# A change to a kernel

A Trainium2 kernel in raw Bass. Each change is traced through the code before it is run; then its result is given, and at the end why.

## The inputs

From the reference program:

~~~python
kernel_name = 'mk_hybrid_d1_jaxref_r8_71bbf6'
~~~

The reference program's inputs, by name, type and shape:

~~~text
L0_attn_a_in_features: float32 [8, 512, 128]
L0_attn_a_w_q: float32 [1024, 128]
L0_attn_a_w_k: float32 [1024, 128]
L0_attn_a_w_v: float32 [1024, 128]
L0_attn_a_w_o: float32 [128, 1024]
L0_attn_b_Wq: float32 [16, 128, 64]
L0_attn_b_Wk: float32 [16, 128, 64]
L0_attn_b_Wv: float32 [16, 128, 64]
L0_attn_b_Wo: float32 [1024, 128]
L0_attn_b_gamma: float32 [128]
L0_attn_b_beta: float32 [128]
L0_ffn_Win: float32 [128, 64]
L0_ffn_bin_: float32 [64]
L0_ffn_W1: float32 [64, 16]
L0_ffn_b1: float32 [64, 16]
L0_ffn_W2: float32 [64, 16]
L0_ffn_b2: float32 [64]
L0_ffn_Wout: float32 [64, 128]
L0_ffn_bout: float32 [128]
~~~

## The kernel

This version passes the check below. Parts that the changes do not touch are left out, as marked.

~~~python
from contextlib import ExitStack
import concourse.bass as bass
from concourse import mybir
F32 = mybir.dt.float32
F32R = mybir.dt.float32r
F16 = mybir.dt.float16
BF16 = mybir.dt.bfloat16
ALU = mybir.AluOpType
ACT = mybir.ActivationFunctionType
AX = mybir.AxisListType
P = 128
MASKED = -3.0e38
LN_EPS = 1e-5
LN_B_EPS = 1e-3
TINY = 1e-30
UNIT_ROWS = [(0, 1), (2,), (3,)]
NU = len(UNIT_ROWS)
PAIR_AT = {0: 0, 1: 128, 2: 0, 3: 0}
def unit_blocks(u):
    return [(i, j) for i in UNIT_ROWS[u] for j in range(i + 1)]
def hybrid_kernel(nc, x_in, a_wq, a_wk, a_wv, a_wo, b_wq, b_wk, b_wv, b_wo, gamma, beta,
                  f_win, f_bin, f_w1, f_b1, f_w2, f_b2, f_wout, f_bout, out):
    B, S, D = x_in.shape
    H, _, E = b_wq.shape
    O = a_wq.shape[0]
    M, INNER = f_w1.shape
    QB = S // P
    NT = B * QB
    OC = O // P
    HP = H // 2
    PAIRS = B * HP
    J = INNER // 2
    SLOTS = 2 * HP
    assert D == P and S == 4 * P and 2 * E == P and 2 * M == P and H * E == O
    with ExitStack() as ctx:
        def sb(name, shape, dt=F32):
            return ctx.enter_context(nc.sbuf_tensor(name, shape, dt))
        sems = {}
        def sem(name):
            if name not in sems:
                sems[name] = ctx.enter_context(nc.semaphore(name))
            return sems[name]
        def wait(eng, name, count):
            if isinstance(count, int) and count <= 0:
                return
            eng.wait_ge(sem(name), count)
        wide = [ctx.enter_context(nc.psum_tensor(f"wide{i}", [P, 2, 512], F32)) for i in range(2)]
        bank = [wide[0][:, 0, :], wide[0][:, 1, :], wide[1][:, 0, :], wide[1][:, 1, :]]
        bank += [ctx.enter_context(nc.psum_tensor(f"bank{i}", [P, 512], F32))[:, :] for i in range(4, 8)]
# ... lines 50 to 61 left out
        JA = J - 2
# ... lines 63 to 73 left out
        wv_b_lo = sb("wv_b_lo", [P, O], F32R)
        wo_up = sb("wo_up", [P, HP, P])
        largest = sb("largest", [P, 1])
        largest_all = sb("largest_all", [P, 1])
        scale_up = sb("scale_up", [P, 1])
        scale_down = sb("scale_down", [P, 1])
        x_sb = sb("x_sb", [P, NT, P])
        y_res = sb("y_res", [P, NT, P])
        xt_hi = sb("xt_hi", [P, B * S], F32R)
        xt_lo = sb("xt_lo", [P, B * S], F32R)
# ... lines 84 to 86 left out
        at_p_t = [prob_hl[u][:, 0:1024].bitcast(F32) for u in range(NU)]
        around = ExitStack()
        def around_heads(name, shape, dt=F32):
            return around.enter_context(nc.sbuf_tensor(name, shape, dt))
        at_x = around_heads("at_x", [P, S])
        at_g = around_heads("at_g", [P, S])
        at_v = around_heads("at_v", [P, 2, S])
        ffn_x = around_heads("ffn_x", [P, S])
        around.close()
        prob_t = [sb(f"prob_t{u}", [P, 16, P], F16) for u in range(NU)]
        q_sb = [sb(f"q_sb{k}", [P, S]) for k in range(2)]
        k_sb = [sb(f"k_sb{k}", [P, S]) for k in range(2)]
# ... lines 99 to 101 left out
        ffn_g = sb("ffn_g", [P, S])
        def split_product(pe, dst, lhs_hi, lhs_lo, rhs_hi, rhs_lo, start=True, stop=True):
            pe.matmul(dst, lhs_hi, rhs_hi, start=start, stop=False)
            pe.matmul(dst, lhs_hi, rhs_lo, start=False, stop=False)
            return pe.matmul(dst, lhs_lo, rhs_hi, start=False, stop=stop)
        def scores(pe, dst, u):
            for i in UNIT_ROWS[u]:
                c, n = PAIR_AT[i], (i + 1) * P
                pe.matmul(dst[:, c:c + n], at_g[:, i * P:(i + 1) * P], at_x[:, 0:n], start=(i == UNIT_ROWS[u][0]),
                          stop=False)
            for i in UNIT_ROWS[u]:
                c = PAIR_AT[i] + i * P
                last = pe.matmul(dst[:, c:c + P], ident_bf[:, :], mask_bf[:, :], start=False,
                                 stop=(i == UNIT_ROWS[u][-1]))
            return last
        def row_maxima(dve, src, u, neg_max):
            for i in UNIT_ROWS[u]:
                c = PAIR_AT[i]
                last = dve.tensor_reduce(neg_max[:, i:i + 1], src[:, c:c + (i + 1) * P], AX.X, ALU.max,
                                         negate=True)
            return last
        def exponentials(act, src, u, neg_max, sums):
            for i in UNIT_ROWS[u]:
                c, n = PAIR_AT[i], (i + 1) * P
                last = act.activation(prob[u][:, c:c + n], src[:, c:c + n], ACT.Exp,
                                      bias=neg_max[:, i:i + 1], accum_out=sums[:, i:i + 1])
            return last
        def transposes(pe, dst, src, n):
            for k in range(n):
                last = pe.transpose(dst[:, k * P:(k + 1) * P], src[:, k * P:(k + 1) * P], ident[:, :])
            return last
        def weighted_values(pe, u, v):
            for k, (i, j) in enumerate(unit_blocks(u)):
                last = pe.matmul(UO[:, i * P:(i + 1) * P], at_p_t[u][:, k * P:(k + 1) * P], v[:, j * P:(j + 1) * P],
                                 start=(j == 0), stop=(j == i))
            return last
        def prepare_loads_scalar(act):
            for k, (dst, src) in enumerate(a_loads):
                act.dma_start(dst, src).then_inc(sem(LOADED_QK_A if k < 2 else LOADED_A), 16)
        def load_tokens(sp, *bs):
            for b in bs:
                sp.dma_start(x_sb[:, seq(b), :], x_tiles[:, seq(b), :]).then_inc(sem(f"x_in{b}"), 16)
        def prepare_loads_sync(sp):
            load_tokens(sp, 0)
# ... lines 146 to 157 left out
        def prepare_gpsimd(pool):
# ... lines 159 to 161 left out
            for m, value in ((rs_power, -0.5), (minus_one, -1.0), (ln_eps, LN_EPS), (ln_b_eps, LN_B_EPS)):
                pool.memset(m[:, :], value).then_inc(sem("const_0"), 1)
            pool.memset(b2_2[:, :], 0.0).then_inc(sem("b2_zeroed"), 1)
            pool.wait_ge(sem("const_0"), 7)
            for m in (ident, ident_bf):
                pool.affine_select(out=m[:, :], in_=m[:, :], compare_op=ALU.not_equal, fill=1.0, base=0,
                                   pattern=[[-1, P]], channel_multiplier=1).then_inc(sem("consts"), 1)
            pool.affine_select(out=mask_bf[:, :], in_=mask_bf[:, :], compare_op=ALU.is_ge, fill=MASKED, base=0,
                               pattern=[[-1, P]], channel_multiplier=1).then_inc(sem("consts"), 1)
            pool.wait_ge(sem("const_0"), 7)
            front_gpsimd(pool, -2)
            front_gpsimd(pool, -1)
        def scale_gpsimd(pool):
            pool.wait_ge(sem("largest"), 1)
            pool.partition_all_reduce(largest_all[:, :], largest[:, :], P, bass.bass_isa.ReduceOp.max)\
                .then_inc(sem("largest_all"), 1)
        def prepare_tensor(pe):
            pe.wait_ge(sem("consts"), 3)
            attn_turn_tensor(pe, 0)
            pe.wait_ge(sem(LOADED_QK_A), 2 * 16)
            for c in range(OC):
                last = pe.matmul(bank[0][:, 0:P], wq_a[:, c, :], wk_a[:, c, :], start=(c == 0), stop=(c == OC - 1))
            last.then_inc(sem("qk_a_ps"), 1)
            pe.wait_ge(sem("qk_a"), 1)
            attn_g_tensor(pe, 0)
            pe.wait_ge(sem(LOADED_A), 2 * 16)
            for c in range(OC):
                last = pe.transpose(bank[1 + c // 4][:, (c % 4) * P:(c % 4 + 1) * P], wo_a[:, c * P:(c + 1) * P],
                                    ident[:, :])
                if c % 4 == 3:
                    last.then_inc(sem("wo_a_t_ps"), 1)
            pe.wait_ge(sem("wo_a_t"), 2)
            for c in range(OC):
                last = pe.matmul(bank[7][:, 0:P], wv_a[:, c, :], wo_a_t[:, c, :], start=(c == 0), stop=(c == OC - 1))
            last.then_inc(sem("vo_a_ps"), 1)
            pe.wait_ge(sem("vo_a"), 1)
            attn_v_tensor(pe, 0)
        def prepare_scalar(act):
            attn_x_scalar(act, 0)
            act.wait_ge(sem("qk_a_ps"), 1)
            act.activation(qk_a[:, :], bank[0][:, 0:P], ACT.Copy, scale=float(O) ** -0.5).then_inc(sem("qk_a"), 1)
            attn_g_scalar(act, 0)
            act.wait_ge(sem("wo_a_t_ps"), 2)
            act.copy(wo_a_t[:, 4:8, :], bank[2][:, :]).then_inc(sem("wo_a_t"), 1)
            act.wait_ge(sem("vo_a_ps"), 1)
            act.copy(vo_a[:, :], bank[7][:, 0:P]).then_inc(sem("vo_a"), 1)
            attn_v_scalar(act, 0)
        def prepare_vector(dve):
            front_norm_vector(dve, 0)
            front_norm_vector(dve, 1)
            dve.wait_ge(sem("wo_a_t_ps"), 1)
            dve.tensor_copy(wo_a_t[:, 0:4, :], bank[1][:, :]).then_inc(sem("wo_a_t"), 1)
        def largest_vector(dve):
            dve.wait_ge(sem(LOADED_B), ALL_B)
            dve.tensor_reduce(largest[:, 0:1], wv_b[:, :, :], AX.XY, ALU.max, apply_absolute_value=True)\
                .then_inc(sem("largest"), 1)
        def split_weights_scalar(act):
            act.wait_ge(sem(LOADED_B), ALL_B)
            for w, parts in ((wq_b, wq_parts), (wk_b, wk_parts)):
                act.copy(parts[:, :, 0, :], w[:, :, :].rearrange("p (c h) e -> p c (h e)", h=2))\
                    .then_inc(sem("wqk_hi"), 1)
            act.wait_ge(sem("wv_b_scaled"), 1)
            act.copy(wv_b_hi[:, :], wv_b[:, :, :]).then_inc(sem("wv_b_hi"), 1)
        def scale_weights_vector(dve):
            dve.wait_ge(sem("largest_all"), 1)
            dve.tensor_scalar_max(scale_up[:, :], largest_all[:, :], TINY).then_inc(sem("scale_up"), 1)
            dve.wait_ge(sem("scale_up"), 1)
            dve.reciprocal(scale_down[:, :], scale_up[:, :]).then_inc(sem("scale_down"), 1)
            dve.wait_ge(sem("scale_down"), 1)
            dve.tensor_scalar(wv_b[:, :, :], wv_b[:, :, :], scale_down[:, 0:1], None, ALU.mult)\
                .then_inc(sem("wv_b_scaled"), 1)
            dve.tensor_scalar(wo_up[:, :, :], wo_b[:, :, :], scale_up[:, 0:1], None, ALU.mult)\
                .then_inc(sem("wo_up"), 1)
        def split_weights_vector(dve):
            for k, (w, parts) in enumerate(((wq_b, wq_parts), (wk_b, wk_parts))):
                dve.wait_ge(sem("wqk_hi"), k + 1)
                dve.tensor_tensor(parts[:, :, 1, :], w[:, :, :].rearrange("p (c h) e -> p c (h e)", h=2),
                                  parts[:, :, 0, :].bitcast(F32), ALU.subtract).then_inc(sem("wqk_lo"), 1)
            dve.wait_ge(sem("wv_b_hi"), 1)
            dve.wait_ge(sem("wv_b_scaled"), 1)
            dve.tensor_tensor(wv_b_lo[:, :], wv_b[:, :, :].rearrange("p h e -> p (h e)"), wv_b_hi[:, :].bitcast(F32),
                              ALU.subtract).then_inc(sem("wv_b_lo"), 1)
        class Norm:
            def __init__(self, name, eps, applied=True):
                self.name, self.eps = name, eps
                self.stats = sb(f"{name}_stats", [P, QB, 6])
# ... lines 248 to 254 left out
            def tokens(self):
                return self.y[:, :, :].rearrange("p a d -> p (a d)")
        def norm_statistics(dve, norm, src, n):
            wait(dve, f"{norm.name}_mv", n)
            for i in range(QB):
                last = dve.bn_stats(norm.stats[:, i, :], src(i))
            last.then_inc(sem(f"{norm.name}_st"), 1)
            wait(dve, f"{norm.name}_y", n)
            wait(dve, f"{norm.name}_st", n + 1)
            dve.memset(norm.settle[:, 0:1], 0.0)
            for i in range(QB):
                last = dve.bn_aggr(norm.mean_var[:, i, :], norm.stats[:, i, :])
            last.then_inc(sem(f"{norm.name}_mv"), 1)
# ... lines 268 to 290 left out
        def seq(b):
            return bass.ds(b * QB, QB)
        def ffn_project_pe(pe, bk, n, before=()):
            wait(pe, f"fn_y", n + 1)
            for s, c in before:
                wait(pe, s, c)
            transposes(pe, bk, ffn_norm.tokens(), QB)\
                .then_inc(sem("f_xt_ps"), 1)
        def ffn_s_pe(pe, bk, n):
            wait(pe, "f_xt", n + 1)
            pe.matmul(bk[:, :], win2[:, :, :].rearrange("p a m -> p (a m)"), ffn_x[:, :], start=True, stop=True)\
                .then_inc(sem("f_s_ps"), 1)
        def ffn_out_pe(pe, bk, n):
            wait(pe, "f_relu", J * n + J)
            wait(pe, "f_add", JA * n + JA)
            for i in range(QB):
                t = slice(i * P, (i + 1) * P)
                pe.matmul(bk[:, t], ffn_g[:, t], wout2[:, :], start=True, stop=False)
                for j in range(JA, J):
                    last = pe.matmul(bk[:, t], ffn_relu[:, j % RELUS, t], w2_out[:, j - JA, :], start=False,
                                     stop=(j == J - 1))
            last.then_inc(sem("f_o_ps"), 1)
        def ffn_x_act(act, bk, n):
            wait(act, "f_xt_ps", n + 1)
            wait(act, "f_s_ps", n)
            act.copy(ffn_x[:, :], bk[:, :]).then_inc(sem("f_xt"), 1)
        def ffn_s_act(act, bk, n):
            wait(act, "f_s_ps", n + 1)
            wait(act, "f_relu", J * n)
            act.activation(ffn_s[:, :], bk[:, :], ACT.Identity, bias=bin_2[:, 0:1]).then_inc(sem("f_s"), 1)
        def ffn_relu_act(act, n, j):
            if j == 0:
                wait(act, "f_s", n + 1)
            if j >= RELUS:
                wait(act, "f_add", JA * n + j - RELUS + 1)
            elif (j + RELUS) >= JA:
                wait(act, "f_o_ps", n)
            else:
                wait(act, "f_add", JA * (n - 1) + j + RELUS + 1)
            act.activation(ffn_relu[:, j % RELUS, :], ffn_s[:, :], ACT.Relu, bias=b1_2[:, j:j + 1],
                           scale=w1_2[:, j:j + 1]).then_inc(sem("f_relu"), 1)
        def ffn_add_dve(dve, n, j):
            wait(dve, "f_relu", J * n + j + 1)
            if j == 0:
                wait(dve, "f_o_ps", n)
                dve.tensor_scalar(ffn_g[:, :], ffn_relu[:, 0, :], w2_2[:, 0:1], b2_2[:, 0:1], ALU.mult, ALU.add)\
                    .then_inc(sem("f_add"), 1)
            else:
                wait(dve, "f_add", JA * n + j)
                dve.scalar_tensor_tensor(out=ffn_g[:, :], in0=ffn_relu[:, j % RELUS, :], scalar=w2_2[:, j:j + 1],
                                         in1=ffn_g[:, :], op0=ALU.mult, op1=ALU.add)\
                    .then_inc(sem("f_add"), 1)
        def ffn_xb_pool(pool, n, x_written):
            wait(pool, "f_x2", n - 1)
            wait(pool, *x_written)
            pool.tensor_tensor(ffn_xb[:, n % 2 * QB:(n % 2 + 1) * QB, :], x_ffn[:, :, :], bout_sb[:, :].unsqueeze(1).broadcast_to([P, QB, P]), ALU.add)\
                .then_inc(sem("f_xb"), 1)
        def ffn_x_dve(dve, bk, n):
            wait(dve, "f_o_ps", n + 1)
            wait(dve, "f_xb", n + 1)
            dve.tensor_tensor(x_sb[:, seq(n), :], bk[:, :].rearrange("p (a d) -> p a d", d=P),
                              ffn_xb[:, n % 2 * QB:(n % 2 + 1) * QB, :], ALU.add)\
                .then_inc(sem("f_x2"), 1)
        at_norm = Norm("at", ln_eps)
        b_norm = Norm("bn", ln_eps)
# ... lines 356 to 358 left out
        SC, TR, GX, UO, FB = bank[0:3], bank[3:5], bank[5], bank[6], bank[7]
        def holds(step, first, last):
            return first <= step <= last
        def attn_turn_tensor(pe, b):
            wait(pe, "at_y", b + 1)
            transposes(pe, GX, at_norm.tokens(), QB).then_inc(sem("at_xt_ps"), 1)
        def attn_v_tensor(pe, b):
            wait(pe, "at_x", b + 1)
            wait(pe, "at_p", NU * (b - 1) + 1)
            for i in range(QB):
                last = pe.matmul(SC[0][:, i * P:(i + 1) * P], at_x[:, i * P:(i + 1) * P], vo_a[:, :],
                                 start=True, stop=True)
            last.then_inc(sem("at_v_ps"), 1)
        def attn_g_tensor(pe, b):
            wait(pe, "at_x", b + 1)
            pe.matmul(GX[:, :], qk_a[:, :], at_x[:, :], start=True, stop=True).then_inc(sem("at_g_ps"), 1)
        def attn_x_scalar(act, b):
            wait(act, "at_xt_ps", b + 1)
            wait(act, "at_s", NU * b)
            wait(act, "at_v_ps", b)
            act.copy(at_x[:, :], GX[:, :]).then_inc(sem("at_x"), 1)
        def attn_v_scalar(act, b):
            wait(act, "at_v_ps", b + 1)
            wait(act, "at_pv", NU * (b - 1))
            act.copy(at_v[:, b % 2, :], SC[0][:, :]).then_inc(sem("at_v"), 1)
        def attn_g_scalar(act, b):
            wait(act, "at_g_ps", b + 1)
            wait(act, "at_s", NU * b)
            act.copy(at_g[:, :], GX[:, :]).then_inc(sem("at_g"), 1)
        def front_norm_vector(dve, b):
            wait(dve, f"x_in{b}", 16)
            norm_statistics(dve, at_norm, lambda i: x_sb[:, b * QB + i, :], b)
        def front_parts(b):
            return (holds(b, -2, B - 3), holds(b, -1, B - 2), holds(b, 0, B - 1), holds(b, 1, B),
                    holds(b, 2, B + 1), holds(b, 3, B + 2))
        def front_tensor(pe, b):
            norm, attn_1, attn_2, ffn_1, ffn_2, turn = front_parts(b)
            if attn_2:
                wait(pe, "at_g", b + 1)
                wait(pe, "at_v", b + 1)
                for u in range(NU):
                    wait(pe, "at_p", NU * (b - 1) + u + 1)
                    if u == 2:
                        wait(pe, "f_s", b - 1)
                    scores(pe, SC[u], u).then_inc(sem("at_s"), 1)
            if attn_1:
                wait(pe, "at_g", b + 1)
                attn_turn_tensor(pe, b + 1)
            if turn:
                wait(pe, "bn_y", b - 2)
                wait(pe, "f_x2", b - 2)
                transposes(pe, FB, y_res[:, seq(b - 3), :].rearrange("p a d -> p (a d)"), QB)\
                    .then_inc(sem("bn_xt_ps"), 1)
            if attn_2:
                for u in range(NU):
                    wait(pe, "at_p", NU * b + u + 1)
                    wait(pe, "at_pt", NU * b + u - 1)
                    transposes(pe, TR[u % 2], prob[u], len(unit_blocks(u))).then_inc(sem("at_pt_ps"), 1)
            if attn_1:
                attn_g_tensor(pe, b + 1)
                attn_v_tensor(pe, b + 1)
            if ffn_1:
                ffn_project_pe(pe, SC[2], b - 1, before=[("at_p", NU * (b + 1)) if attn_2 else ("f_s", b - 1)])
            if attn_2:
                for u in range(NU):
                    wait(pe, "at_pt", NU * b + u + 1)
                    if u == 0:
                        wait(pe, "at_x2", b)
                    weighted_values(pe, u, at_v[:, b % 2, :]).then_inc(sem("at_pv"), 1)
            if ffn_1:
                ffn_s_pe(pe, SC[2], b - 1)
            if ffn_2:
                wait(pe, "bn_xt_lo", b - 2)
                ffn_out_pe(pe, FB, b - 2)
        def front_scalar(act, b):
            norm, attn_1, attn_2, ffn_1, ffn_2, turn = front_parts(b)
            def relus(*js):
                if ffn_2:
                    for j in js:
                        ffn_relu_act(act, b - 2, j)
            def turned(u):
                if attn_2:
                    wait(act, "at_pt_ps", NU * b + u + 1)
                    wait(act, "at_pv", NU * (b - 1) + u + 1)
                    w = len(unit_blocks(u)) * P
                    act.copy(at_p_t[u][:, 0:w], TR[u % 2][:, 0:w]).then_inc(sem("at_pt"), 1)
            for u in range(NU):
                relus(u)
                if attn_2:
                    wait(act, "at_m", NU * b + u + 1)
                    if u == 0:
                        wait(act, "at_rsum", b)
                    exponentials(act, SC[u], u, at_neg_max, at_sum).then_inc(sem("at_p"), 1)
            if attn_1:
                attn_x_scalar(act, b + 1)
            if turn:
                wait(act, "bn_xt_ps", b - 2)
                act.copy(xt_hi[:, (b - 3) * S:(b - 2) * S], FB[:, :]).then_inc(sem("bn_xt_hi"), 1)
            turned(0)
            relus(3)
            turned(1)
            turned(2)
            relus(4)
            if attn_1:
                attn_g_scalar(act, b + 1)
                attn_v_scalar(act, b + 1)
            relus(5)
            if ffn_1:
                ffn_x_act(act, SC[2], b - 1)
            relus(6, 7)
            if ffn_1:
                ffn_s_act(act, SC[2], b - 1)
        def front_vector(dve, b):
            norm, attn_1, attn_2, ffn_1, ffn_2, turn = front_parts(b)
            def adds(*js):
                if ffn_2:
                    for j in js:
                        if j < JA:
                            ffn_add_dve(dve, b - 2, j)
            if turn:
                ffn_x_dve(dve, FB, b - 3)
            for u in range(NU):
                if attn_2:
                    wait(dve, "at_s", NU * b + u + 1)
                    row_maxima(dve, SC[u], u, at_neg_max).then_inc(sem("at_m"), 1)
                if u == 0 and turn:
                    wait(dve, "f_x2", b - 2)
                    norm_statistics(dve, b_norm, lambda i: x_sb[:, (b - 3) * QB + i, :], b - 3)
                adds(u)
            adds(3)
            if turn:
                wait(dve, "bn_xt_hi", b - 2)
                dve.tensor_tensor(xt_lo[:, (b - 3) * S:(b - 2) * S], FB[:, :],
                                  xt_hi[:, (b - 3) * S:(b - 2) * S].bitcast(F32), ALU.subtract)\
                    .then_inc(sem("bn_xt_lo"), 1)
            adds(4)
            if norm:
                front_norm_vector(dve, b + 2)
            adds(5, 6, 7)
            if attn_2:
                wait(dve, "at_p", NU * b + NU)
                dve.reciprocal(at_rsum[:, :], at_sum[:, :]).then_inc(sem("at_rsum"), 1)
                wait(dve, "at_rsum", b + 1)
                wait(dve, "at_pv", NU * b + NU)
                wait(dve, "f_xb", b)
                for i in range(QB):
                    last = dve.scalar_tensor_tensor(out=x_ffn[:, i, :], in0=UO[:, i * P:(i + 1) * P],
                                                    scalar=at_rsum[:, i:i + 1], in1=x_sb[:, b * QB + i, :],
                                                    op0=ALU.mult, op1=ALU.add)
                last.then_inc(sem("at_x2"), 1)
                wait(dve, "at_x2", b + 1)
                norm_statistics(dve, ffn_norm, lambda i: x_ffn[:, i, :], b)
        def front_gpsimd(pool, b):
            norm, attn_1, attn_2, ffn_1, ffn_2, turn = front_parts(b)
            if ffn_1:
                ffn_xb_pool(pool, b - 1, ("at_x2", b))
            if turn:
                norm_apply(pool, b_norm, lambda i: x_sb[:, (b - 3) * QB + i, :], b - 3,
                           dst=lambda i: y_res[:, (b - 3) * QB + i, :])
            if norm:
                norm_apply(pool, at_norm, lambda i: x_sb[:, (b + 2) * QB + i, :], b + 2, free=[("at_xt_ps", b + 2)])
            if attn_2:
                norm_apply(pool, ffn_norm, lambda i: x_ffn[:, i, :], b, free=[("f_xt_ps", b)])
        NS = 2 * NU
        staging = ExitStack()
        def staged(name, shape):
            return staging.enter_context(nc.sbuf_tensor(name, shape, F32))
# ... lines 526 to 528 left out
        wo_a = staged("wo_a", [P, O])
# ... lines 530 to 533 left out
        wo_a_t = staged("wo_a_t", [P, OC, P])
        staging.close()
        LOADED_QK_A, LOADED_A, LOADED_B, LOADED_F = "load_qk_a", "load_a", "load_b", "load_f"
# ... lines 537 to 557 left out
        ALL_B, ALL_F = 16 * len(b_loads), 16 * len(f_loads)
        v_hi = sb("v_hi", [P, SLOTS * QB * P], F16)
        v_lo = sb("v_lo", [P, SLOTS * QB * P], F16)
        RELUS = 4
        ffn_relu = v_hi[:, 0:2 * RELUS * S].bitcast(F32).rearrange("p (r t) -> p r t", t=S)
        neg_max = [sb(f"neg_max{k}", [P, 2, QB]) for k in range(2)]
        sums = [sb(f"sums{k}", [P, 2, QB]) for k in range(2)]
        rsum = [sb(f"rsum{k}", [P, 2, QB]) for k in range(2)]
        QK, CT, MB, YA = bank[4], bank[5], bank[6], bank[7]
        VB = [MB, CT, YA, bank[0]]
        VSLICES = 2 * QB
        LAG = 4
        SCALE_STEP, SPLIT_STEP = 2, B
        DRAIN = 2 * HP + 3
        relu_two = sb("relu_two", [P, 2, S])
        ffn_xt = x_attn[:, :, :].rearrange("p a d -> p (a d)")
        x_beta, y_gb = at_norm.y, b_norm.y
        y_norm = Norm("yn", ln_b_eps, applied=False)
        def relu_at(b, p, s):
            if b == B and p > 0:
                k = (p - 1) * NU + s
                return (B - 2, k) if k < J else None
            c, j = (b - 2, p - 1) if p > 0 else (b - 3, J - 1)
            return (c, j) if s == 0 and 0 <= c < B and c != B - 2 else None
# ... lines 582 to 590 left out
        def leaves(b, p):
            if b == B and p == 4:
                return B - 2
            return b - 3 if p == 1 and 0 <= b - 3 < B and b - 3 != B - 2 else None
        def pair_exists(b, p):
            return 0 <= HP * b + p < PAIRS
        def earlier(b, p, n):
            return (b, p - n) if p >= n else (b - 1, p - n + HP)
        def later(b, p):
            return (b, p + 1) if p + 1 < HP else (b + 1, 0)
        def number(b, p):
            return b * HP + p
        def unit_width(u):
            return len(unit_blocks(u)) * P
        def score_banks(p, u):
            return wide[(NU * p + u) % 2]
        def v_slot_at(b, p):
            return (b % 2 * HP + p) * (QB * P)
        def v_dst(buf, b, k):
            whole = buf[:, :].rearrange("p (s r) -> p s r", r=QB * P)
            slot = b % 2 * HP + k % 2 * (HP // 2)
            return whole[:, bass.ds(slot, HP // 2), bass.ds(k // 2 * P, P)]
        def first_values_tensor(pe, k):
            wait(pe, "v_lo", k - len(VB) + 1)
            x = slice(k // 2 * P, (k // 2 + 1) * P)
            half = slice(k % 2 * 512, (k % 2 + 1) * 512)
            split_product(pe, VB[k % len(VB)], xt_hi[:, x], xt_lo[:, x], wv_b_hi[:, half], wv_b_lo[:, half])\
                .then_inc(sem("v_ps"), 1)
# ... lines 619 to 627 left out
        def values_scalar(act, b, k, bk):
            wait(act, "v_ps", number(b, k) + 1)
            act.copy(v_dst(v_hi, b, k), bk[:, :].rearrange("p (s c) -> p s c", c=P)).then_inc(sem("v_hi"), 1)
        def values_vector(dve, b, k, bk):
            wait(dve, "v_hi", number(b, k) + 1)
            dve.tensor_tensor(v_dst(v_lo, b, k), bk[:, :].rearrange("p (s c) -> p s c", c=P), v_dst(v_hi, b, k),
                              ALU.subtract).then_inc(sem("v_lo"), 1)
        def project_tensor(pe, b, p, parts, done):
            n = number(b, p)
            wait(pe, *(("k_sb", n) if done == "q_ps" else ("q_sb", n + 1)))
            if done == "q_ps" and p == 1:
                wait(pe, "g_xt", b - 1)
            if done == "q_ps" and p == 2:
                wait(pe, "g_s", b - 1)
            if done == "q_ps" and p == 3:
                wait(pe, "g_done", b - 2)
            at = bass.ds(b * S, S)
            split_product(pe, QK, parts[:, p, 0, :], parts[:, p, 1, :], xt_hi[:, at], xt_lo[:, at])\
                .then_inc(sem(done), 1)
        def queries_scalar(act, b, p):
            n = number(b, p)
            wait(act, "q_ps", n + 1)
            wait(act, "s2", n - 1)
            act.activation(q_sb[p % 2][:, :], QK, ACT.Copy, scale=float(E) ** -0.5).then_inc(sem("q_sb"), 1)
        def keys_scalar(act, b, p):
            n = number(b, p)
            wait(act, "k_ps", n + 1)
            wait(act, "s2", n - 1)
            act.copy(k_sb[p % 2][:, :], QK).then_inc(sem("k_sb"), 1)
# ... lines 657 to 698 left out
        def context_turn_tensor(pe, b, p):
            n = number(b, p)
            wait(pe, "ctx", n + 1)
            wait(pe, "v_lo", min(n + 2 + VSLICES, PAIRS))
            transposes(pe, MB, ctx_sb[:, :, :, :].rearrange("p a h e -> p (a h e)"), QB).then_inc(sem("ctx_t_ps"), 1)
# ... lines 704 to 771 left out
        def split_vector(dve, b, p, u):
            n = number(b, p)
            w = 2 * unit_width(u)
            wait(dve, f"p{u}", n + 1)
            wait(dve, f"pt_hi{u}", 16 * n)
            wait(dve, f"pt{u}", 16 * n)
            dve.tensor_copy(prob_hl[u][:, 0:w], prob_2[u][:, 0:w]).then_inc(sem(f"ph{u}"), 1)
# ... lines 779 to 858 left out
        def back_sum_vector(dve, c):
            wait(dve, "y_ps", HP * (c + 1))
            wait(dve, "bn_y", B)
            tokens = y_res[:, seq(c), :]
            dve.tensor_tensor(tokens, YA[:, :].rearrange("p (a d) -> p a d", d=P), tokens, ALU.add)\
                .then_inc(sem("y_acc"), 1)
        def back_statistics(dve, norm, src, done, c):
            for i in range(QB):
                last = dve.bn_stats(norm.stats[:, i, :], src(i))
            last.then_inc(sem(f"{done}_st"), 1)
        def back_moments(dve, norm, done, c):
            wait(dve, f"{done}_st", c + 1)
            for i in range(QB):
                last = dve.bn_aggr(norm.mean_var[:, i, :], norm.stats[:, i, :])
            last.then_inc(sem(f"{done}_mv"), 1)
        def back_rstd_gpsimd(pool, norm, done, c):
            wait(pool, f"{done}_mv", c + 1)
            pool.tensor_tensor(norm.var_eps[:, :], norm.mean_var[:, :, 1], norm.eps[:, :], ALU.add)\
                .then_inc(sem(f"{done}_ve"), 1)
            wait(pool, f"{done}_ve", c + 1)
            pool.tensor_tensor(norm.rstd[:, :], norm.var_eps[:, :], rs_power[:, :], ALU.pow)\
                .then_inc(sem(f"{done}_rstd"), 1)
        def back_center_vector(dve, c):
            wait(dve, "gy_mv", c + 1)
            for i in range(QB):
                last = dve.scalar_tensor_tensor(out=y_gb[:, i, :], in0=y_res[:, c * QB + i, :],
                                                scalar=y_norm.mean_var[:, i, 0:1], in1=gamma_sb[:, :],
                                                op0=ALU.subtract, op1=ALU.mult)
            last.then_inc(sem("g_c"), 1)
# ... lines 888 to 907 left out
        def back_done_vector(dve, c):
            wait(dve, "g_o_ps", c + 1)
            wait(dve, "g_xb", c + 1)
            wait(dve, "stored", 16 * c)
            dve.tensor_tensor(x_done[:, :, :], QK[:, :].rearrange("p (a d) -> p a d", d=P),
                              ffn_xb[:, c % 2 * QB:(c % 2 + 1) * QB, :],
                              ALU.add).then_inc(sem("g_done"), 1)
# ... lines 915 to 945 left out
        def bank_left(b, p):
            return min(number(b, p) + 2, PAIRS)
        def back_turn_tensor(pe, c):
            wait(pe, "g_y", 2 * c + 2)
            wait(pe, "g_done", c if c == B - 1 else c - 1)
            wait(pe, "k_sb", bank_left(c + 1, 7))
            transposes(pe, QK, ffn_norm.tokens(), QB).then_inc(sem("g_xt_ps"), 1)
        def back_s_tensor(pe, c):
            wait(pe, "g_xt", c + 1)
            wait(pe, "k_sb", bank_left(c + 2, 0))
            pe.matmul(QK[:, :], win2[:, :, :].rearrange("p a m -> p (a m)"), ffn_xt, start=True, stop=True)\
                .then_inc(sem("g_s_ps"), 1)
        def back_out_tensor(pe, c):
            wait(pe, "g_add", J * c + J)
            wait(pe, "g_done", c)
            wait(pe, "g_s", min(c + 2, B) if c != B - 2 else c + 1)
            wait(pe, "k_sb", bank_left(c + 3, 1))
            for i in range(QB):
                last = pe.matmul(QK[:, i * P:(i + 1) * P], ffn_g[:, i * P:(i + 1) * P], wout2[:, :],
                                 start=True, stop=True)
            last.then_inc(sem("g_o_ps"), 1)
        def back_xt_scalar(act, c):
            wait(act, "g_xt_ps", c + 1)
            wait(act, "g_s_ps", c)
            act.copy(ffn_xt, QK[:, :]).then_inc(sem("g_xt"), 1)
        def back_s_scalar(act, c):
            wait(act, "g_s_ps", c + 1)
            wait(act, "g_relu", J * c)
            act.activation(ffn_s[:, :], QK[:, :], ACT.Identity, bias=bin_2[:, 0:1]).then_inc(sem("g_s"), 1)
        def back_relu_scalar(act, c, j):
            wait(act, "g_s", c + 1)
            wait(act, "g_add", J * c + j - 1)
            act.activation(relu_two[:, j % 2, :], ffn_s[:, :], ACT.Relu, bias=b1_2[:, j:j + 1],
                           scale=w1_2[:, j:j + 1]).then_inc(sem("g_relu"), 1)
        block = ctx.enter_context(nc.Block())
        def over_front(eng, body):
            for b in range(B + 3):
                body(eng, b)
        def over_pairs(eng, body):
            for b in range(B):
                for p in range(HP):
                    body(eng, b, p)
            for d in range(DRAIN):
                body(eng, B + d // HP, d % HP)
        @block.sync
        def _(sp):
            prepare_loads_sync(sp)
            over_pairs(sp, heads_sync)
            sp.wait_ge(sem("stored"), 16 * B)
        @block.gpsimd
        def _(pool):
            prepare_gpsimd(pool)
            pool.wait_ge(sem(LOADED_F), ALL_F)
            for b in range(B + 3):
                front_gpsimd(pool, b)
                if b == SCALE_STEP:
                    scale_gpsimd(pool)
            over_pairs(pool, heads_gpsimd)
        @block.tensor
        def _(pe):
            prepare_tensor(pe)
            pe.wait_ge(sem(LOADED_F), ALL_F)
            pe.wait_ge(sem("w2_out"), J - JA)
            over_front(pe, front_tensor)
            pe.wait_ge(sem("wv_b_lo"), 1)
            pe.wait_ge(sem("wqk_lo"), 2)
            pe.wait_ge(sem("wo_up"), 1)
            pe.wait_ge(sem("bn_xt_lo"), B)
            for k in range(VSLICES):
                first_values_tensor(pe, k)
            project_tensor(pe, 0, 0, wq_parts, "q_ps")
            project_tensor(pe, 0, 0, wk_parts, "k_ps")
            pe.wait_ge(sem("v_lo"), VSLICES)
            over_pairs(pe, heads_tensor)
        @block.scalar
        def _(act):
            prepare_loads_scalar(act)
            prepare_scalar(act)
            act.wait_ge(sem(LOADED_F), ALL_F)
            for b in range(B + 3):
                front_scalar(act, b)
                if b == SPLIT_STEP:
                    split_weights_scalar(act)
            for k in range(VSLICES):
                values_scalar(act, 0, k, VB[k % len(VB)])
            queries_scalar(act, 0, 0)
            keys_scalar(act, 0, 0)
            over_pairs(act, heads_scalar)
        @block.vector
        def _(dve):
            prepare_vector(dve)
            dve.wait_ge(sem(LOADED_F), ALL_F)
            for j in range(JA, J):
                dve.tensor_scalar(w2_out[:, j - JA, :], wout2[:, :], w2_2[:, j:j + 1], None, ALU.mult)\
                    .then_inc(sem("w2_out"), 1)
            for b in range(B + 3):
                front_vector(dve, b)
                if b == SCALE_STEP:
                    largest_vector(dve)
                if b == SPLIT_STEP - 1:
                    scale_weights_vector(dve)
                if b == SPLIT_STEP:
                    split_weights_vector(dve)
            for k in range(VSLICES):
                values_vector(dve, 0, k, VB[k % len(VB)])
            over_pairs(dve, heads_vector)
_INS = ['L0_attn_a_in_features', 'L0_attn_a_w_q', 'L0_attn_a_w_k', 'L0_attn_a_w_v', 'L0_attn_a_w_o',
        'L0_attn_b_Wq', 'L0_attn_b_Wk', 'L0_attn_b_Wv', 'L0_attn_b_Wo', 'L0_attn_b_gamma', 'L0_attn_b_beta',
        'L0_ffn_Win', 'L0_ffn_bin_', 'L0_ffn_W1', 'L0_ffn_b1', 'L0_ffn_W2', 'L0_ffn_b2', 'L0_ffn_Wout',
        'L0_ffn_bout']
def kernel(**inputs):
# ... lines 1057 to 1061 left out
    for name in _INS:
        a = np.ascontiguousarray(inputs[name])
        arrays[f"in_{name}"] = a
        args.append(nc.dram_tensor(f"in_{name}", a.shape, mybir.dt.from_np(a.dtype), kind="ExternalInput").ap())
    shape = inputs[_INS[0]].shape
    args.append(nc.dram_tensor("out_x", shape, F32, kind="ExternalOutput").ap())
# ... lines 1068 to 1071 left out
~~~

## The check

Each version is built for the chip and then run in the instruction-level simulator with its race detector on. The run must end, and the outputs must be finite and agree with the reference within bounds. A version can fail by a data race, a semaphore race, a deadlock, NaN or inf, wrong values, a read of memory that it has not written, or a refusal by the build. The simulator fills memory that was never written with NaN and refuses most reads of bytes that still belong to an earlier tile.

## Change 1, to the kernel above

~~~diff
--- before.py
+++ after.py
@@ -74,7 +74,7 @@
         wv_b_lo = sb("wv_b_lo", [P, O], F32R)
         wo_up = sb("wo_up", [P, HP, P])
         largest = sb("largest", [P, 1])
-        largest_all = sb("largest_all", [P, 1])
+        mean_of_rows = sb("mean_of_rows", [P, P])
         scale_up = sb("scale_up", [P, 1])
         scale_down = sb("scale_down", [P, 1])
         x_sb = sb("x_sb", [P, NT, P])
@@ -92,6 +92,8 @@
         at_g = around_heads("at_g", [P, S])
         at_v = around_heads("at_v", [P, 2, S])
         ffn_x = around_heads("ffn_x", [P, S])
+        RELUS = 4
+        ffn_relu = around_heads("ffn_relu", [P, RELUS, S])
         around.close()
         prob_t = [sb(f"prob_t{u}", [P, 16, P], F16) for u in range(NU)]
         q_sb = [sb(f"q_sb{k}", [P, S]) for k in range(2)]
@@ -162,6 +164,7 @@
             for m, value in ((rs_power, -0.5), (minus_one, -1.0), (ln_eps, LN_EPS), (ln_b_eps, LN_B_EPS)):
                 pool.memset(m[:, :], value).then_inc(sem("const_0"), 1)
             pool.memset(b2_2[:, :], 0.0).then_inc(sem("b2_zeroed"), 1)
+            pool.memset(mean_of_rows[:, :], 1.0 / P).then_inc(sem("mean_of_rows"), 1)
             pool.wait_ge(sem("const_0"), 7)
             for m in (ident, ident_bf):
                 pool.affine_select(out=m[:, :], in_=m[:, :], compare_op=ALU.not_equal, fill=1.0, base=0,
@@ -171,10 +174,11 @@
             pool.wait_ge(sem("const_0"), 7)
             front_gpsimd(pool, -2)
             front_gpsimd(pool, -1)
-        def scale_gpsimd(pool):
-            pool.wait_ge(sem("largest"), 1)
-            pool.partition_all_reduce(largest_all[:, :], largest[:, :], P, bass.bass_isa.ReduceOp.max)\
-                .then_inc(sem("largest_all"), 1)
+        def scale_tensor(pe):
+            pe.wait_ge(sem("largest"), 1)
+            pe.wait_ge(sem("mean_of_rows"), 1)
+            pe.wait_ge(sem("at_g"), B)
+            pe.matmul(GX[:, 0:1], mean_of_rows[:, :], largest[:, :], start=True, stop=True).then_inc(sem("scale_ps"), 1)
         def prepare_tensor(pe):
             pe.wait_ge(sem("consts"), 3)
             attn_turn_tensor(pe, 0)
@@ -184,9 +188,10 @@
             last.then_inc(sem("qk_a_ps"), 1)
             pe.wait_ge(sem("qk_a"), 1)
             attn_g_tensor(pe, 0)
+            attn_scores_tensor(pe, 0)
             pe.wait_ge(sem(LOADED_A), 2 * 16)
             for c in range(OC):
-                last = pe.transpose(bank[1 + c // 4][:, (c % 4) * P:(c % 4 + 1) * P], wo_a[:, c * P:(c + 1) * P],
+                last = pe.transpose(TR[c // 4][:, (c % 4) * P:(c % 4 + 1) * P], wo_a[:, c * P:(c + 1) * P],
                                     ident[:, :])
                 if c % 4 == 3:
                     last.then_inc(sem("wo_a_t_ps"), 1)
@@ -195,22 +200,21 @@
                 last = pe.matmul(bank[7][:, 0:P], wv_a[:, c, :], wo_a_t[:, c, :], start=(c == 0), stop=(c == OC - 1))
             last.then_inc(sem("vo_a_ps"), 1)
             pe.wait_ge(sem("vo_a"), 1)
-            attn_v_tensor(pe, 0)
+            attn_v_tensor(pe, 0, 1)
         def prepare_scalar(act):
             attn_x_scalar(act, 0)
             act.wait_ge(sem("qk_a_ps"), 1)
             act.activation(qk_a[:, :], bank[0][:, 0:P], ACT.Copy, scale=float(O) ** -0.5).then_inc(sem("qk_a"), 1)
             attn_g_scalar(act, 0)
             act.wait_ge(sem("wo_a_t_ps"), 2)
-            act.copy(wo_a_t[:, 4:8, :], bank[2][:, :]).then_inc(sem("wo_a_t"), 1)
+            act.copy(wo_a_t[:, 4:8, :], TR[1][:, :]).then_inc(sem("wo_a_t"), 1)
             act.wait_ge(sem("vo_a_ps"), 1)
             act.copy(vo_a[:, :], bank[7][:, 0:P]).then_inc(sem("vo_a"), 1)
-            attn_v_scalar(act, 0)
         def prepare_vector(dve):
             front_norm_vector(dve, 0)
             front_norm_vector(dve, 1)
             dve.wait_ge(sem("wo_a_t_ps"), 1)
-            dve.tensor_copy(wo_a_t[:, 0:4, :], bank[1][:, :]).then_inc(sem("wo_a_t"), 1)
+            dve.tensor_copy(wo_a_t[:, 0:4, :], TR[0][:, :]).then_inc(sem("wo_a_t"), 1)
         def largest_vector(dve):
             dve.wait_ge(sem(LOADED_B), ALL_B)
             dve.tensor_reduce(largest[:, 0:1], wv_b[:, :, :], AX.XY, ALU.max, apply_absolute_value=True)\
@@ -223,8 +227,8 @@
             act.wait_ge(sem("wv_b_scaled"), 1)
             act.copy(wv_b_hi[:, :], wv_b[:, :, :]).then_inc(sem("wv_b_hi"), 1)
         def scale_weights_vector(dve):
-            dve.wait_ge(sem("largest_all"), 1)
-            dve.tensor_scalar_max(scale_up[:, :], largest_all[:, :], TINY).then_inc(sem("scale_up"), 1)
+            dve.wait_ge(sem("scale_ps"), 1)
+            dve.tensor_scalar_max(scale_up[:, :], GX[:, 0:1], TINY).then_inc(sem("scale_up"), 1)
             dve.wait_ge(sem("scale_up"), 1)
             dve.reciprocal(scale_down[:, :], scale_up[:, :]).then_inc(sem("scale_down"), 1)
             dve.wait_ge(sem("scale_down"), 1)
@@ -362,9 +366,18 @@
         def attn_turn_tensor(pe, b):
             wait(pe, "at_y", b + 1)
             transposes(pe, GX, at_norm.tokens(), QB).then_inc(sem("at_xt_ps"), 1)
-        def attn_v_tensor(pe, b):
+        def attn_scores_tensor(pe, b):
+            wait(pe, "at_g", b + 1)
+            for u in range(NU):
+                wait(pe, "at_p", NU * (b - 1) + u + 1)
+                if u == 0:
+                    wait(pe, "at_v", b)
+                if u == 2:
+                    wait(pe, "f_s", b - 1)
+                scores(pe, SC[u], u).then_inc(sem("at_s"), 1)
+        def attn_v_tensor(pe, b, left):
             wait(pe, "at_x", b + 1)
-            wait(pe, "at_p", NU * (b - 1) + 1)
+            wait(pe, "at_p", left)
             for i in range(QB):
                 last = pe.matmul(SC[0][:, i * P:(i + 1) * P], at_x[:, i * P:(i + 1) * P], vo_a[:, :],
                                  start=True, stop=True)
@@ -377,10 +390,15 @@
             wait(act, "at_s", NU * b)
             wait(act, "at_v_ps", b)
             act.copy(at_x[:, :], GX[:, :]).then_inc(sem("at_x"), 1)
-        def attn_v_scalar(act, b):
-            wait(act, "at_v_ps", b + 1)
-            wait(act, "at_pv", NU * (b - 1))
-            act.copy(at_v[:, b % 2, :], SC[0][:, :]).then_inc(sem("at_v"), 1)
+        def attn_v_vector(dve, b):
+            wait(dve, "at_v_ps", b + 1)
+            wait(dve, "at_pv", NU * (b - 1))
+            dve.tensor_copy(at_v[:, b % 2, :], SC[0][:, :]).then_inc(sem("at_v"), 1)
+        def turned(eng, copy, b, u):
+            wait(eng, "at_pt_ps", NU * b + u + 1)
+            wait(eng, "at_pv", NU * (b - 1) + u + 1)
+            w = len(unit_blocks(u)) * P
+            copy(at_p_t[u][:, 0:w], TR[u % 2][:, 0:w]).then_inc(sem(f"at_pt{u}"), 1)
         def attn_g_scalar(act, b):
             wait(act, "at_g_ps", b + 1)
             wait(act, "at_s", NU * b)
@@ -393,55 +411,48 @@
                     holds(b, 2, B + 1), holds(b, 3, B + 2))
         def front_tensor(pe, b):
             norm, attn_1, attn_2, ffn_1, ffn_2, turn = front_parts(b)
-            if attn_2:
-                wait(pe, "at_g", b + 1)
-                wait(pe, "at_v", b + 1)
-                for u in range(NU):
-                    wait(pe, "at_p", NU * (b - 1) + u + 1)
-                    if u == 2:
-                        wait(pe, "f_s", b - 1)
-                    scores(pe, SC[u], u).then_inc(sem("at_s"), 1)
+            if attn_2 and b > 0:
+                attn_scores_tensor(pe, b)
             if attn_1:
                 wait(pe, "at_g", b + 1)
                 attn_turn_tensor(pe, b + 1)
-            if turn:
-                wait(pe, "bn_y", b - 2)
-                wait(pe, "f_x2", b - 2)
-                transposes(pe, FB, y_res[:, seq(b - 3), :].rearrange("p a d -> p (a d)"), QB)\
-                    .then_inc(sem("bn_xt_ps"), 1)
             if attn_2:
                 for u in range(NU):
                     wait(pe, "at_p", NU * b + u + 1)
-                    wait(pe, "at_pt", NU * b + u - 1)
+                    if u == 1:
+                        wait(pe, "f_x2", b - 2)
+                    if u == 2:
+                        wait(pe, "at_pt0", b + 1)
                     transposes(pe, TR[u % 2], prob[u], len(unit_blocks(u))).then_inc(sem("at_pt_ps"), 1)
             if attn_1:
                 attn_g_tensor(pe, b + 1)
-                attn_v_tensor(pe, b + 1)
+                wait(pe, "at_v", b + 1)
+                attn_v_tensor(pe, b + 1, NU * b + 1)
             if ffn_1:
                 ffn_project_pe(pe, SC[2], b - 1, before=[("at_p", NU * (b + 1)) if attn_2 else ("f_s", b - 1)])
             if attn_2:
+                wait(pe, "at_v", b + 1)
+                wait(pe, "at_x2", b)
                 for u in range(NU):
-                    wait(pe, "at_pt", NU * b + u + 1)
-                    if u == 0:
-                        wait(pe, "at_x2", b)
+                    wait(pe, f"at_pt{u}", b + 1)
                     weighted_values(pe, u, at_v[:, b % 2, :]).then_inc(sem("at_pv"), 1)
             if ffn_1:
                 ffn_s_pe(pe, SC[2], b - 1)
+            if turn:
+                wait(pe, "bn_y", b - 2)
+                wait(pe, "bn_xt_lo", b - 3)
+                transposes(pe, FB, y_res[:, seq(b - 3), :].rearrange("p a d -> p (a d)"), QB)\
+                    .then_inc(sem("bn_xt_ps"), 1)
             if ffn_2:
-                wait(pe, "bn_xt_lo", b - 2)
-                ffn_out_pe(pe, FB, b - 2)
+                wait(pe, "at_pt1", min(b + 1, B))
+                wait(pe, "f_x2", b - 2)
+                ffn_out_pe(pe, TR[1], b - 2)
         def front_scalar(act, b):
             norm, attn_1, attn_2, ffn_1, ffn_2, turn = front_parts(b)
             def relus(*js):
                 if ffn_2:
                     for j in js:
                         ffn_relu_act(act, b - 2, j)
-            def turned(u):
-                if attn_2:
-                    wait(act, "at_pt_ps", NU * b + u + 1)
-                    wait(act, "at_pv", NU * (b - 1) + u + 1)
-                    w = len(unit_blocks(u)) * P
-                    act.copy(at_p_t[u][:, 0:w], TR[u % 2][:, 0:w]).then_inc(sem("at_pt"), 1)
             for u in range(NU):
                 relus(u)
                 if attn_2:
@@ -451,23 +462,23 @@
                     exponentials(act, SC[u], u, at_neg_max, at_sum).then_inc(sem("at_p"), 1)
             if attn_1:
                 attn_x_scalar(act, b + 1)
-            if turn:
-                wait(act, "bn_xt_ps", b - 2)
-                act.copy(xt_hi[:, (b - 3) * S:(b - 2) * S], FB[:, :]).then_inc(sem("bn_xt_hi"), 1)
-            turned(0)
+            if attn_2:
+                turned(act, act.copy, b, 0)
             relus(3)
-            turned(1)
-            turned(2)
+            if attn_2:
+                turned(act, act.copy, b, 2)
             relus(4)
             if attn_1:
                 attn_g_scalar(act, b + 1)
-                attn_v_scalar(act, b + 1)
             relus(5)
             if ffn_1:
                 ffn_x_act(act, SC[2], b - 1)
             relus(6, 7)
             if ffn_1:
                 ffn_s_act(act, SC[2], b - 1)
+            if turn:
+                wait(act, "bn_xt_ps", b - 2)
+                act.copy(xt_hi[:, (b - 3) * S:(b - 2) * S], FB[:, :]).then_inc(sem("bn_xt_hi"), 1)
         def front_vector(dve, b):
             norm, attn_1, attn_2, ffn_1, ffn_2, turn = front_parts(b)
             def adds(*js):
@@ -476,7 +487,7 @@
                         if j < JA:
                             ffn_add_dve(dve, b - 2, j)
             if turn:
-                ffn_x_dve(dve, FB, b - 3)
+                ffn_x_dve(dve, TR[1], b - 3)
             for u in range(NU):
                 if attn_2:
                     wait(dve, "at_s", NU * b + u + 1)
@@ -485,15 +496,21 @@
                     wait(dve, "f_x2", b - 2)
                     norm_statistics(dve, b_norm, lambda i: x_sb[:, (b - 3) * QB + i, :], b - 3)
                 adds(u)
+                if u == 1 and holds(b, 4, B + 3):
+                    wait(dve, "bn_xt_hi", b - 3)
+                    dve.tensor_tensor(xt_lo[:, (b - 4) * S:(b - 3) * S], FB[:, :],
+                                      xt_hi[:, (b - 4) * S:(b - 3) * S].bitcast(F32), ALU.subtract)\
+                        .then_inc(sem("bn_xt_lo"), 1)
+            if b == 0:
+                attn_v_vector(dve, 0)
+            if attn_2:
+                turned(dve, dve.tensor_copy, b, 1)
             adds(3)
-            if turn:
-                wait(dve, "bn_xt_hi", b - 2)
-                dve.tensor_tensor(xt_lo[:, (b - 3) * S:(b - 2) * S], FB[:, :],
-                                  xt_hi[:, (b - 3) * S:(b - 2) * S].bitcast(F32), ALU.subtract)\
-                    .then_inc(sem("bn_xt_lo"), 1)
-            adds(4)
             if norm:
                 front_norm_vector(dve, b + 2)
+            adds(4)
+            if attn_1:
+                attn_v_vector(dve, b + 1)
             adds(5, 6, 7)
             if attn_2:
                 wait(dve, "at_p", NU * b + NU)
@@ -558,16 +575,15 @@
         ALL_B, ALL_F = 16 * len(b_loads), 16 * len(f_loads)
         v_hi = sb("v_hi", [P, SLOTS * QB * P], F16)
         v_lo = sb("v_lo", [P, SLOTS * QB * P], F16)
-        RELUS = 4
-        ffn_relu = v_hi[:, 0:2 * RELUS * S].bitcast(F32).rearrange("p (r t) -> p r t", t=S)
         neg_max = [sb(f"neg_max{k}", [P, 2, QB]) for k in range(2)]
         sums = [sb(f"sums{k}", [P, 2, QB]) for k in range(2)]
         rsum = [sb(f"rsum{k}", [P, 2, QB]) for k in range(2)]
         QK, CT, MB, YA = bank[4], bank[5], bank[6], bank[7]
-        VB = [MB, CT, YA, bank[0]]
+        VB = [bank[0], bank[1], GX, UO]
         VSLICES = 2 * QB
         LAG = 4
-        SCALE_STEP, SPLIT_STEP = 2, B
+        SCALE_STEP, SPLIT_STEP = B - 2, B
+        FIRST_VALUES = {B + 1: range(0, VSLICES // 2), B + 2: range(VSLICES // 2, VSLICES)}
         DRAIN = 2 * HP + 3
         relu_two = sb("relu_two", [P, 2, S])
         ffn_xt = x_attn[:, :, :].rearrange("p a d -> p (a d)")
@@ -998,21 +1014,25 @@
             pool.wait_ge(sem(LOADED_F), ALL_F)
             for b in range(B + 3):
                 front_gpsimd(pool, b)
-                if b == SCALE_STEP:
-                    scale_gpsimd(pool)
             over_pairs(pool, heads_gpsimd)
         @block.tensor
         def _(pe):
             prepare_tensor(pe)
             pe.wait_ge(sem(LOADED_F), ALL_F)
             pe.wait_ge(sem("w2_out"), J - JA)
-            over_front(pe, front_tensor)
-            pe.wait_ge(sem("wv_b_lo"), 1)
+            for b in range(B + 3):
+                front_tensor(pe, b)
+                if b == SCALE_STEP + 1:
+                    scale_tensor(pe)
+                if b in FIRST_VALUES:
+                    pe.wait_ge(sem("wv_b_lo"), 1)
+                    pe.wait_ge(sem("bn_xt_lo"), 1)
+                    pe.wait_ge(sem("at_x2"), B)
+                    for k in FIRST_VALUES[b]:
+                        first_values_tensor(pe, k)
             pe.wait_ge(sem("wqk_lo"), 2)
             pe.wait_ge(sem("wo_up"), 1)
             pe.wait_ge(sem("bn_xt_lo"), B)
-            for k in range(VSLICES):
-                first_values_tensor(pe, k)
             project_tensor(pe, 0, 0, wq_parts, "q_ps")
             project_tensor(pe, 0, 0, wk_parts, "k_ps")
             pe.wait_ge(sem("v_lo"), VSLICES)
@@ -1026,8 +1046,9 @@
                 front_scalar(act, b)
                 if b == SPLIT_STEP:
                     split_weights_scalar(act)
-            for k in range(VSLICES):
-                values_scalar(act, 0, k, VB[k % len(VB)])
+                if b in FIRST_VALUES:
+                    for k in FIRST_VALUES[b]:
+                        values_scalar(act, 0, k, VB[k % len(VB)])
             queries_scalar(act, 0, 0)
             keys_scalar(act, 0, 0)
             over_pairs(act, heads_scalar)
@@ -1042,12 +1063,14 @@
                 front_vector(dve, b)
                 if b == SCALE_STEP:
                     largest_vector(dve)
-                if b == SPLIT_STEP - 1:
+                if b == SCALE_STEP + 1:
                     scale_weights_vector(dve)
                 if b == SPLIT_STEP:
                     split_weights_vector(dve)
-            for k in range(VSLICES):
-                values_vector(dve, 0, k, VB[k % len(VB)])
+                if b in FIRST_VALUES:
+                    for k in FIRST_VALUES[b]:
+                        values_vector(dve, 0, k, VB[k % len(VB)])
+            front_vector(dve, B + 3)
             over_pairs(dve, heads_vector)
 _INS = ['L0_attn_a_in_features', 'L0_attn_a_w_q', 'L0_attn_a_w_k', 'L0_attn_a_w_v', 'L0_attn_a_w_o',
         'L0_attn_b_Wq', 'L0_attn_b_Wk', 'L0_attn_b_Wv', 'L0_attn_b_Wo', 'L0_attn_b_gamma', 'L0_attn_b_beta',
~~~

### Trace

1. Hunks in diff order.
- `largest_all` goes and `mean_of_rows` [P,P] F32 comes.
- `ffn_relu` [P,4,S] moves from an alias of `v_hi` into the `around` stack.
- Pool gains `memset(mean_of_rows)` with its own semaphore.
- `scale_gpsimd` becomes `scale_tensor`, a matmul into `GX[:, 0:1]` (bank 5) with `scale_ps`.
- Prepare: `attn_scores_tensor(pe, 0)` is hoisted. The `wo_a` transposes move from banks 1, 2 to `TR` (banks 3, 4). `attn_v_tensor(pe, 0, 1)` takes an explicit `at_p` count, and `attn_v_scalar` goes.
- `scale_weights_vector` reads `GX`.
- New `attn_scores_tensor`, `attn_v_vector` and `turned`. `at_pt` splits into `at_pt0..2`.
- `front_tensor`: the scores run only for b > 0, the `turn` transposes move late, and `ffn_out` goes to `TR[1]`.
- `front_scalar` and `front_vector`: the values copy and turned(1) move to VectorE, and `xt_lo` moves one step later.
- `VB` becomes banks 0, 1, 5, 6, `SCALE_STEP` becomes B-2, and `FIRST_VALUES` runs at steps B+1 and B+2.
- The engine bodies follow, with an extra `front_vector(dve, B + 3)`.

2. `ffn_relu` placement. The `around` tensors take 2+2+4+2 = 10 KiB (S = 512), and `ffn_relu` takes 10 to 18 KiB. After `around.close()`, `prob_t` takes 3 × 4 KiB = 12 KiB, `q_sb` reaches 16 KiB and `k_sb` reaches 20 KiB. So `ffn_relu` lies under `prob_t2`, `q_sb` and `k_sb0`, and never reaches `ffn_g`. The first printed overwriter is `queries_scalar(0,0)`, which waits `q_ps`. TensorE raises that after every `ffn_out_pe`, which itself waits `f_add` and `f_relu`; the skill's TensorE page gives matmuls in-order completion. Closed for these printed lines. The net space growth elsewhere is about 0.5 KiB.

3. Scale. `mean_of_rows` is filled with 1/P and `largest` is [P,1], so the product is their mean on every partition. It is a positive scale, and `scale_down` undoes `scale_up`, so it need not be the maximum. The waits are `largest`, `mean_of_rows` and `at_g >= B`, the last read of bank 5 by ScalarE. VectorE reads one PSUM input, which is legal. `first_values_tensor` reuses GX only after `wv_b_lo`, which follows `scale_up`. Closed.

4. Prepare, b = 0. `attn_scores_tensor(0)` waits `at_g >= 1`. Bank 0 held the `qk_a` product, and TensorE has waited `qk_a`. It raises `at_s` to 3. `wo_a_t` is covered in banks 3 and 4 by `wo_a_t >= 2`. `attn_v_tensor(0, left=1)` waits `at_p >= 1`: ScalarE needs `at_m >= 1`, and VectorE needs `at_s >= 1`, already raised. No cycle. Values 0 land in SC[0] with `at_v_ps` = 1.

5. Step 0. The turn of sequence 1 goes to GX after `at_g >= 1`. The prob transposes wait `at_p` 1, 2, 3, and unit 2 waits `at_pt0 >= 1` before reusing bank 3. `attn_g_tensor(1)` waits `at_x >= 2`. Then `wait(pe, "at_v", b + 1)` is `at_v >= 1`, so values 0 have been copied, and `attn_v_tensor(1, 1)` writes values 1 into SC[0], raising `at_v_ps` to 2. TensorE next waits `at_v >= 1` again, then `at_pt0`, `at_pt1` and `at_pt2 >= 1`, and issues the weighted values.

6. Who reads values 1? `attn_v_vector(dve, 1)` in `front_vector(0)`: `dve.tensor_copy(at_v[:, b % 2, :], SC[0][:, :])`, which raises `at_v` to 2. It stands after `turned(dve, ..., 0, 1)` and `front_norm_vector(dve, 2)`.

7. Who next writes bank 0? Step 1, `attn_scores_tensor(pe, 1)`. Its waits are `at_g >= 2`, `at_p >= 1`, and at u = 0 `wait(pe, "at_v", b)`, which is `at_v >= 1`. Values 1 are released only at `at_v = 2`. The removed `front_tensor` line waited `at_v` for `b + 1`. Does another chain cover it?
- `at_g = 2` comes from ScalarE, which waits `at_g_ps >= 2` and `at_s >= 3`; no VectorE action after `at_v = 1` is needed.
- `at_pt1 >= 1` comes from VectorE, but it is raised before the copy of values 1 in program order.
- ScalarE's step 0 waits (`at_m` up to 3, `at_pt_ps`, `at_xt_ps`) need nothing later on VectorE.
- `at_x2` is waited with count 0, hence skipped. `ffn_1`, `ffn_2` and `turn` are false at step 0.

So nothing orders the VectorE read of bank 0 before TensorE's scores of sequence 1, which start there with `start=True`. The skill's PSUM page also calls two engines on one bank and quadrant at once a collision.

8. Other trips. For b = 2 the wait is `at_v >= 2` while 3 is needed; step 1 has no `ffn_2`, so no `f_add` wait covers it either. From step 2 on, `ffn_out_pe` waits `f_add` counts that include `adds(5)`, placed after `attn_v_vector`, so for b >= 3 that chain orders it. The early trips stay open.

9. Bank 4 shared by turned(1) and `ffn_out`: `ffn_out_pe(TR[1])` waits `at_pt1` for `min(b + 1, B)`, and the u = 1 transposes wait `f_x2` for b-2, raised by `ffn_x_dve(TR[1], b - 3)`. Closed.

10. Bank 7: the turn of c = b-3 waits `bn_xt_lo >= b-3`, raised by VectorE after u = 1 of the same step, which needs `bn_xt_hi` from ScalarE's previous step. No cycle. The last one comes from `front_vector(B + 3)`, before the final `bn_xt_lo >= B` can pass. First values wait `bn_xt_lo >= 1` and `at_x2 >= B`, so sequence 0 and UO are ready.

11. The hidden staging lines leave open what lies under the earlier `v_hi` writes; the verdict does not rest on them. No printed cycle or illegal operand precedes step 1. The fault met first should be the unordered pair on bank 0: VectorE's copy of values 1 against TensorE's scores of sequence 1. A data race is the expected outcome.

Verdict before the run: it fails with a data race (chance of passing: 5 in 100).

### Result

The version failed with a data race.

~~~text
PsumBankConflict: PSUM bank conflict (core 0): PE WRITE(wide0) and the earlier DVE READ(wide0) both use PSUM bank 0, partitions 0-31, and nothing orders them: the earlier instruction is DVE instruction #37 and engine PE is only synchronized with DVE instructions through #27.
Prior Instruction I-12654 : DVE TensorCopy wait:S[at_v_ps]>=2 out=[dt.float32@at_v_set+512:[[1024, 128], [1, 512]]] in=[dt.float32@wide0_set:[[1024, 128], [1, 512]]]  update:S[at_v]++1
Current Instruction I-2421 :  PE Matmult wait:S[at_v]>=1 out=[dt.float32@wide0_set:[[1024, 128], [1, 128]]] in=[dt.float32@at_x_set:[[512, 128], [1, 128]], dt.float32@at_g_set:[[512, 128], [1, 128]]] start_tensor_calc=True stop_tensor_calc=False tile_size=(128, 128) tile_position=(0, 0) 
~~~

## Trying a fix

Steps 7 and 8 found this. PE's start=True Matmult on wide0, waiting S[at_v]>=1, is unordered against DVE instruction #37, the TensorCopy that waits S[at_v_ps]>=2; PE knows DVE only through #27. Scores of sequence b > 0 need at_v >= b + 1. Sequence 0 precedes its values and needs no count.

~~~diff
--- before.py
+++ after.py
@@ -372,5 +372,5 @@
                 wait(pe, "at_p", NU * (b - 1) + u + 1)
                 if u == 0:
-                    wait(pe, "at_v", b)
+                    wait(pe, "at_v", b + 1 if b > 0 else 0)
                 if u == 2:
                     wait(pe, "f_s", b - 1)
~~~

Scores of sequence b > 0 now follow the copy that frees bank 0, on every trip, while the hoisted call with b = 0 still waits for nothing. That copy stands in front_vector(b - 1), behind adds(4) and waits that TensorE has already served in its step b - 1, so no cycle appears. The remaining risk is a fault hidden behind the first: the moved bank 7 turn, the early first values, or storage under the left-out lines. Chance of passing: 88 in 100.

The patched version passed the check.

The pass confirms that one count closes both open trips, b = 1 and b = 2, and that the wait brings no deadlock; the patched version was not run on a chip. It cures the fault and gives up no safe overlap. The forecast's "still waits for nothing" is wrong: the call with b = 0 waits `at_g >= 1`; its waits for `at_p`, `at_v` and `f_s` have counts of 0 or less and are skipped. The other hunks passed together, none tested alone.

## Why change 1 failed

The rule is that an engine may write a PSUM bank, in the quadrants that another engine reads, only when the write is ordered after that engine's last read, by a wait for the count that the reader raises or by a chain of other waits. It comes from the message and from the Trainium skill's PSUM page, which says that such an overlap raises an error and corrupts the read. Before the change, `wait(pe, "at_v", b + 1)` in `front_tensor` gave that order. On a chip the copy could also come late and read scores in place of values (not run).

The trace in hindsight. The forecast was right, and step 7 decided it. Step 8 also holds in its second open trip, b = 2, which the message does not report; the patched version closes it too. Step 2 stopped at "the first printed overwriter", and step 11 left the staging overlay to left-out lines. The patched version's pass shows that the checker met no fault in either place, nor in the bank 4 and bank 7 handovers of steps 9 and 10.

To carry over. When a change moves a write or a read of a PSUM bank, or rewrites a wait between them, compute the count that the bank's last read raises and check that the next writer waits for it or is ordered after it by other waits. Try the first trips separately, since later trips may be ordered by unrelated waits.
